# A change to a kernel

A Trainium2 kernel in raw Bass. Each change is traced through the code before it is run; then its result is given, and at the end why.

## The inputs

From the reference program:

~~~python
kernel_name = 'mk_adj_preln_d2_adj_r2_c246d4'
~~~

The reference program's inputs, by name, type and shape:

~~~text
x: float32 [32, 256, 512]
adj: float32 [256, 256]
L0_gnn_W_lang: float32 [512, 512]
L0_gnn_W_grav: float32 [512, 512]
L0_gnn_W_V: float32 [512, 512]
L0_gnn_W_O: float32 [512, 512]
L0_gnn_gate_logit: float32 []
L0_gnn_log_sigma: float32 []
L1_gnn_bias: float32 [512]
~~~

## The kernel

This version passes the check below.

~~~python
from contextlib import ExitStack
import concourse.bass as bass
from concourse import mybir
F32 = mybir.dt.float32
F32R = mybir.dt.float32r
ALU = mybir.AluOpType
ACT = mybir.ActivationFunctionType
P = 128
LN_EPS = 1e-5
EPS = 1e-8
def adjacency_block(nc, x, adj, w_lang_t, w_grav_t, w_v, w_o_t, gate_logit, log_sigma, bias, out):
    B, N, D = x.shape
    DC = D // P
    NC = N // P
    GP = 2
    C = GP * NC
    PAIRS = B // GP
    assert (D, N) == (512, 256) and PAIRS % 2 == 0 and PAIRS >= 4 and DC == C == 4
    x_pairs = x.rearrange("(p g) (k r) d -> p r (g k) d", g=GP, r=P)
    out_pairs = out.rearrange("(p g) (k r) d -> p r (g k) d", g=GP, r=P)
    with ExitStack() as ctx:
        def sb(name, shape, dt=F32):
            return ctx.enter_context(nc.sbuf_tensor(name, shape, dt))
        def hi_lo(name, shape):
            return [sb(name + "_hi", shape, F32R), sb(name + "_lo", shape, F32R)]
        def sem(name):
            return ctx.enter_context(nc.semaphore(name))
        ring = [ctx.enter_context(nc.psum_tensor(f"ring{j}", [P, 512], F32)) for j in range(3)]
        rows = ctx.enter_context(nc.psum_tensor("rows", [P, GP, N], F32))
        gram_l = [ctx.enter_context(nc.psum_tensor(f"gram_l{b}", [P, NC, N], F32)) for b in range(GP)]
        gram_g = [ctx.enter_context(nc.psum_tensor(f"gram_g{b}", [P, NC, N], F32)) for b in range(GP)]
        k_turned = gram_l
        PLACES = [(name, j) for name in ("zl_lo", "zg_lo", "x1_ready", "v_lo") for j in range(4)]
        TURNS_AND_OUTPUTS = [("hT_lo", 0), ("hT_lo", 1), ("out_ready", 0), ("hT_lo", 2), ("out_ready", 1), ("hT_lo", 3),
                             ("out_ready", 2), ("out_ready", 3)]
        PLACES += TURNS_AND_OUTPUTS
        assert len(PLACES) % 3 == 0
        def place_of(name, j):
            return PLACES.index((name, j))
        ident = sb("ident", [P, P])
        ones = sb("ones", [P, P])
        ones_r = sb("ones_r", [P, P], F32R)
        neg_half = sb("neg_half", [P, C])
        adj_raw = sb("adj_raw", [P, NC, N])
        mask = sb("mask", [P, NC, N])
        adj2 = hi_lo("adj2", [P, NC, N])
        bias_b = sb("bias_b", [P, D])
        scal = sb("scal", [P, 12])
        GATE, LSIG, E_GATE, SIGMA, DEN, W_L, W_G, TWO_S2, INV, NEG_INV = range(10)
        w_lang = hi_lo("w_lang", [P, DC, D])
        w_grav = hi_lo("w_grav", [P, DC, D])
        w_vo = hi_lo("w_vo", [P, DC, D])
        x_in = [sb(f"x_in{i}", [P, C, D]) for i in range(2)]
        x1 = sb("x1", [P, C, D])
        h = sb("h", [P, C, D])
        hT = hi_lo("hT", [P, DC, C * P])
        zl_parts = sb("zl_parts", [P, 2, DC, C * P], F32R)
        zg_parts = sb("zg_parts", [P, 2, DC, C * P], F32R)
        zl = [zl_parts[:, 1], zl_parts[:, 0]]
        zg = [zg_parts[:, 1], zg_parts[:, 0]]
        v = hi_lo("v", [P, C, D])
        kernels = sb("kernels", [P, 2 * GP, NC * N])
        kl = [kernels[:, b].rearrange("p (k n) -> p k n", k=NC) for b in range(GP)]
        kg = [kernels[:, GP + b].rearrange("p (k n) -> p k n", k=NC) for b in range(GP)]
        blocks_l = sb("blocks_l", [P, GP, 2, P])
        blocks_g = sb("blocks_g", [P, GP, 2, P])
        kT = [hi_lo(f"kT{b}", [P, NC, N]) for b in range(GP)]
        h1s = hi_lo("h1s", [P, C, D])
        sq_b = sb("sq_b", [P, GP, N])
        diag = hi_lo("diag", [P, C, P])
        unused = sb("unused", [P, 2, C, P], mybir.dt.bfloat16)
        def col(name, n=C, dt=F32):
            return sb("c_" + name, [P, n], dt)
        st0, st1 = sb("st0", [P, C, 6]), sb("st1", [P, C, 6])
        mv0, mv1 = sb("mv0", [P, C, 2]), sb("mv1", [P, C, 2])
        ve0, rs0, nm0 = col("ve0"), col("rs0"), col("nm0")
        ve1, rs1, nm1 = col("ve1"), col("rs1"), col("nm1")
        nrm2, nrm2c, rn, sq = col("nrm2"), col("nrm2c"), col("rn"), col("sq")
        rn_s = [col("rn_hi", dt=F32R), col("rn_lo", dt=F32R)]
        sq_s = [col("sq_hi", dt=F32R), col("sq_lo", dt=F32R)]
        sum_l, sum_g = col("sum_l"), col("sum_g")
        deg_l, degc_l, inv_l, fac_l = col("deg_l"), col("degc_l"), col("inv_l"), col("fac_l")
        degc_g, inv_g, fac_g = col("degc_g"), col("inv_g"), col("fac_g")
        raw_lang = kernels
        raw_v = x_in[1]
        raw_grav = raw_o = x1
        wv_s, wo_s = v, h1s
        names = """wait_carrier ld_x_0 ld_x_1 ld_x_2 ld_x_3 x_moved ld_adj ld_small ld_lang_0 ld_lang_1 ld_lang_2 ld_lang_3 ld_grav ld_wv ld_wo st_out_0 st_out_1 st_out_2 st_out_3
            c_ident c_ones c_mask c_adj2 c_exp c_col c_lang_hi c_lang_lo c_grav_hi c_grav_lo
            c_wv_hi c_wv_lo c_wo_hi c_wo_lo mm_wvo c_vo_hi c_vo_lo
            stat0 var0 rstd0 norm0 h_ready mm_t hT_hi hT_lo
            mm_zl zl_hi zl_lo mm_zg zg_hi zg_lo mm_v v_hi v_lo
            mm_gl blocks_l_out mm_fix_l fixed_l dg_l nrm_c rn_ready rn_split diag_l mm_bcl kl_mask kl_sum
            mm_gg blocks_g_out mm_fix_g fixed_g dg_g sq_split diag_g mm_bcg sqb y_lin y_dist kg_exp kg_sum
            col_l col_g kg_scaled k_ready mm_kt kT_hi kT_lo
            mm_o x1_ready stat1 var1 rstd1 norm1 h1_f h1_hi h1_lo x1_bias mm_l out_ready""".split()
        S = {n: sem(n) for n in names}
        def after(eng, name, per, p, n):
            value = per * p + n
            if isinstance(value, int) and value <= 0:
                return
            eng.wait_ge(S[name], value)
        def standing_alone(eng):
            eng.sem_inc(S["wait_carrier"], 1)
        f = lambda t: t.bitcast(F32)
        def pairs(eng, one_pair):
            one_pair(0, 0, first=True)
            with eng.Fori(0, (PAIRS - 2) // 2) as turn:
                one_pair(2 * turn + 1, 1)
                one_pair(2 * turn + 2, 0)
            one_pair(PAIRS - 1, 1, last=True)
        def ring_bank(name, j):
            return ring[place_of(name, j) % 3]
        block = ctx.enter_context(nc.Block())
        @block.sync
        def _(sp):
            def load(p, par, c):
                sp.dma_start(x_in[par][:, c, :], x_pairs[p][:, c, :]).then_inc(S[f"ld_x_{c}"], 16)
            for c in range(C):
                load(0, 0, c)
            by_rows = lambda w: w.rearrange("(c r) e -> r c e", r=P)
            for j in range(DC):
                e = slice(j * P, (j + 1) * P)
                sp.dma_start(raw_lang[:, :, e], by_rows(w_lang_t)[:, :, e]).then_inc(S[f"ld_lang_{j}"], 16)
            sp.dma_start(raw_grav[:], by_rows(w_grav_t)).then_inc(S["ld_grav"], 16)
            sp.dma_start(raw_v[:], by_rows(w_v)).then_inc(S["ld_wv"], 16)
            sp.dma_start(adj_raw[:], by_rows(adj)).then_inc(S["ld_adj"], 16)
            sp.wait_ge(S["c_grav_lo"], 1)
            sp.dma_start(raw_o[:], by_rows(w_o_t)).then_inc(S["ld_wo"], 16)
            sp.wait_ge(S["c_wv_lo"], 1)
            for c in range(C):
                load(1, 1, c)
            def store(q, c):
                after(sp, "out_ready", C, q + 1, c + 1)
                sp.dma_start(out_pairs[q][:, c, :], x1[:, c, :]).then_inc(S[f"st_out_{c}"], 16)
            def one_pair(p, par, first=False, last=False):
                if not first:
                    for c in range(C):
                        if not last:
                            after(sp, "x_moved", C, p - 1, c + 1)
                            load(p + 1, 1 - par, c)
                    for c in range(C):
                        store(p - 1, c)
            pairs(sp, one_pair)
            for c in range(C):
                store(PAIRS - 1, c)
            for c in range(C):
                sp.wait_ge(S[f"st_out_{c}"], 16 + 16 * PAIRS)
        @block.tensor
        def _(pe):
            def product(dst, lhs, rhs, terms, then=None):
                todo = [(lhs(a, t), rhs(b, t)) for t in range(terms) for a, b in ((0, 0), (0, 1), (1, 0))]
                for n, (l, r) in enumerate(todo):
                    mm = pe.matmul(dst, l, r, start=(n == 0), stop=(n == len(todo) - 1))
                if then is not None:
                    mm.then_inc(S[then], 1)
            def bank(reader, j, p, prior=None):
                place = place_of(reader, j)
                name, j = PLACES[(place - 3) % len(PLACES)]
                ahead = {"hT_lo": 1, "x1_ready": -1}.get(name, 0)
                if prior is not None:
                    after(pe, *prior)
                else:
                    after(pe, name, 4, p + ahead - (place < 3), j + 1)
                return ring[place % 3]
            def turn_h_chunk(p, j, prior=None):
                if j == 0:
                    after(pe, "h_ready", C, p + 1, C)
                dst = bank("hT_lo", j, p, prior)
                for c in range(C):
                    mm = pe.transpose(dst[:, c * P:(c + 1) * P], h[:, c, j * P:(j + 1) * P], ident[:])
                mm.then_inc(S["mm_t"], 1)
            def project_z(p, reader, w, done, split=None):
                for j in range(DC):
                    dst = bank(reader, j, p)
                    if split is not None:
                        pe.wait_ge(S[split], j + 1)
                    product(dst[:], lambda a, t: w[a][:, t, j * P:(j + 1) * P], lambda b, t: hT[b][:, t, :], DC, done)
            def project_v(p, js, first):
                for j in js:
                    dst = bank("v_lo", j, p, ("c_vo_lo", 0, 0, DC) if first and j < 3 else None)
                    product(dst[:], lambda a, t: hT[a][:, t, j * P:(j + 1) * P], lambda b, t: w_vo[b][:, t, :], DC, "mm_v")
            def gram(dst, z, parts, b, done):
                c = NC * b
                product(dst[b][:, 0, :], lambda a, t: z[a][:, t, c * P:(c + 1) * P],
                        lambda a, t: z[a][:, t, b * N:(b + 1) * N], DC)
                for t in range(DC):
                    mm = pe.matmul(dst[b][:, 1, :], z[0][:, t, (c + 1) * P:(c + 2) * P],
                                   parts[:, :, t, (c + 1) * P:(c + 2) * P], start=(t == 0), stop=(t == DC - 1))
                mm.then_inc(S[done], 1)
            def mirror(p, dst, blocks, copied, done):
                for b in range(GP):
                    after(pe, copied, GP, p, b + 1)
                    pe.matmul(dst[b][:, 1, P:2 * P], blocks[:, b, 1, :], ident[:], is_transpose=True,
                              start=False, stop=True, skip_group_check=True)
                    pe.transpose(dst[b][:, 1, 0:P], blocks[:, b, 0, :], ident[:]).then_inc(S[done], 1)
            def spread(done):
                for a in range(2):
                    mm = pe.matmul(rows[:].rearrange("p a n -> p (a n)"), ones_r[:], diag[a][:].rearrange("p c r -> p (c r)"),
                                   start=(a == 0), stop=(a == 1))
                mm.then_inc(S[done], 1)
            def turn_k(q, bs=range(GP)):
                for b in bs:
                    after(pe, "k_ready", GP, q, b + 1)
                    for m in range(NC):
                        for k in range(NC):
                            mm = pe.transpose(k_turned[b][:, m, k * P:(k + 1) * P], kl[b][:, k, m * P:(m + 1) * P], ident[:])
                    mm.then_inc(S["mm_kt"], 1)
            def attend(p, prior=None, js=range(C)):
                for j in js:
                    b, k = divmod(j, NC)
                    dst = bank("x1_ready", j, p, prior if j < 3 else None)
                    after(pe, "kT_lo", GP, p - 1, b + 1)
                    product(dst[:], lambda a, t: kT[b][a][:, t, k * P:(k + 1) * P], lambda a, t: v[a][:, NC * b + t, :], NC, "mm_o")
            def convolve_chunk(p, j, prior=None):
                b, m = divmod(j, NC)
                dst = bank("out_ready", j, p, prior)
                after(pe, "h1_lo", C, p - 1, NC * (b + 1))
                product(dst[:], lambda a, t: adj2[a][:, t, m * P:(m + 1) * P], lambda a, t: h1s[a][:, NC * b + t, :], NC, "mm_l")
            def one_pair(p, par, first=False, last=False):
                after(pe, "hT_lo", DC, p, DC)
                if first:
                    project_z(p, "zl_lo", w_lang, "mm_zl", "c_lang_lo")
                    pe.wait_ge(S["c_grav_lo"], 1)
                    project_z(p, "zg_lo", w_grav, "mm_zg")
                    pe.wait_ge(S["c_wv_lo"], 1)
                    pe.wait_ge(S["c_wo_lo"], 1)
                    for j in range(DC):
                        dst = bank("x1_ready", j, p, ("c_vo_lo", 0, 0, 1) if j == 3 else None)
                        product(dst[:], lambda a, t: wv_s[a][:, t, j * P:(j + 1) * P], lambda b, t: wo_s[b][:, t, :], DC, "mm_wvo")
                else:
                    project_z(p, "zl_lo", w_lang, "mm_zl")
                    turn_k(p - 1)
                    project_z(p, "zg_lo", w_grav, "mm_zg")
                    attend(p)
                after(pe, "zl_lo", DC, p, DC)
                for b in range(GP):
                    gram(gram_l, zl, zl_parts, b, "mm_gl")
                after(pe, "zg_lo", DC, p, DC)
                for b in range(GP):
                    after(pe, "y_lin", GP, p - 1, b + 1)
                    gram(gram_g, zg, zg_parts, b, "mm_gg")
                mirror(p, gram_l, blocks_l, "blocks_l_out", "mm_fix_l")
                project_v(p, (0,), first)
                mirror(p, gram_g, blocks_g, "blocks_g_out", "mm_fix_g")
                project_v(p, (1,), first)
                after(pe, "diag_l", 2, p, 2)
                spread("mm_bcl")
                project_v(p, (2,), first)
                after(pe, "kl_sum", C, p, C)
                after(pe, "diag_g", 2, p, 2)
                spread("mm_bcg")
                project_v(p, (3,), first)
                for name, j in TURNS_AND_OUTPUTS:
                    if name == "hT_lo" and not last:
                        turn_h_chunk(p, j, ("v_lo", C, p, C) if first and j == 3 else None)
                    if name == "out_ready" and not first:
                        convolve_chunk(p, j, ("v_lo", C, p, C) if last and j in (1, 2) else None)
            pe.wait_ge(S["c_ident"], 2)
            for j in range(C):
                turn_h_chunk(-1, j)
            pe.wait_ge(S["c_ones"], 3)
            pairs(pe, one_pair)
            for b in range(GP):
                turn_k(PAIRS - 1, (b,))
                attend(PAIRS, ("out_ready", C, PAIRS - 1, C), (NC * b, NC * b + 1))
            for j in range(C):
                convolve_chunk(PAIRS, j, None if j == 3 else ("x1_ready", C, PAIRS - 1, 2 if j == 0 else C))
        @block.scalar
        def _(act):
            def round_hi(dst, src, done):
                act.activation(dst, src, ACT.Copy).then_inc(S[done], 1)
            def split_hi(p, made, place, dst, done, js=range(4)):
                for j in js:
                    after(act, made, 4, p, j + 1)
                    round_hi(dst[0][:, j, :], ring_bank(place, j)[:], done)
            def normalise_h(p, par):
                after(act, "norm0", 1, p, 1)
                after(act, "mm_t", DC, p - 1, DC)
                if not (isinstance(p, int) and p < 2):
                    after(act, "h1_lo", C, p - 2, C)
                for c in range(C):
                    act.activation(h[:, c, :], x_in[par][:, c, :], ACT.Relu, bias=nm0[:, c:c + 1],
                                   scale=rs0[:, c:c + 1]).then_inc(S["h_ready"], 1)
            def normalise_h1(q, cs=range(C), half=0):
                after(act, "norm1", 1, q, half + 1)
                for c in cs:
                    act.activation(h1s[0][:, c, :], x1[:, c, :], ACT.Relu, bias=nm1[:, c:c + 1],
                                   scale=rs1[:, c:c + 1]).then_inc(S["h1_hi"], 1)
            def copy_blocks(p, g, blocks, made, done):
                for b in range(GP):
                    after(act, made, GP, p, b + 1)
                    act.activation(blocks[:, b].rearrange("p a n -> p (a n)"),
                                   g[b][:].rearrange("p k n -> p (k n)")[:, P:3 * P], ACT.Copy).then_inc(S[done], 1)
            def copy_sq_rows(p):
                after(act, "mm_bcg", 1, p, 1)
                act.activation(sq_b[:], rows[:], ACT.Copy).then_inc(S["sqb"], 1)
            def gauss(q, b):
                after(act, "y_dist", C, q, NC * (b + 1))
                act.activation(kg[b][:], kg[b][:], ACT.Exp, scale=scal[:, NEG_INV:NEG_INV + 1]).then_inc(S["kg_exp"], 1)
            def scale_g(q, b):
                after(act, "col_g", 3 * GP, q, 3 * (b + 1))
                for k in range(NC):
                    c = NC * b + k
                    act.activation(kg[b][:, k, :], kg[b][:, k, :], ACT.Copy, scale=fac_g[:, c:c + 1]).then_inc(S["kg_scaled"], 1)
            def kernel_hi(q, bs=range(GP)):
                for b in bs:
                    after(act, "mm_kt", GP, q, b + 1)
                    round_hi(kT[b][0][:], k_turned[b][:], "kT_hi")
            normalise_h(0, 0)
            split_hi(0, "mm_t", "hT_lo", hT, "hT_hi")
            act.wait_ge(S["ld_small"], 48)
            act.activation(scal[:, E_GATE:E_GATE + 1], scal[:, GATE:GATE + 1], ACT.Exp, scale=-1.0).then_inc(S["c_exp"], 1)
            act.activation(scal[:, SIGMA:SIGMA + 1], scal[:, LSIG:LSIG + 1], ACT.Exp).then_inc(S["c_exp"], 1)
            act.wait_ge(S["ld_grav"], 16)
            round_hi(w_grav[0][:], raw_grav[:], "c_grav_hi")
            def one_pair(p, par, first=False, last=False):
                q = p - 1
                if first:
                    split_hi(p, "mm_zl", "zl_lo", zl, "zl_hi", (0, 1))
                    act.wait_ge(S["ld_wv"], 16)
                    round_hi(wv_s[0][:], raw_v[:], "c_wv_hi")
                    split_hi(p, "mm_zl", "zl_lo", zl, "zl_hi", (2, 3))
                    act.wait_ge(S["ld_wo"], 16)
                    round_hi(wo_s[0][:], raw_o[:], "c_wo_hi")
                    split_hi(p, "mm_zg", "zg_lo", zg, "zg_hi")
                    split_hi(0, "mm_wvo", "x1_ready", w_vo, "c_vo_hi")
                    copy_blocks(p, gram_l, blocks_l, "mm_gl", "blocks_l_out")
                    copy_blocks(p, gram_g, blocks_g, "mm_gg", "blocks_g_out")
                else:
                    gauss(q, 0)
                    gauss(q, 1)
                    split_hi(p, "mm_zl", "zl_lo", zl, "zl_hi", (0,))
                    scale_g(q, 0)
                    split_hi(p, "mm_zl", "zl_lo", zl, "zl_hi", (1,))
                    scale_g(q, 1)
                    split_hi(p, "mm_zl", "zl_lo", zl, "zl_hi", (2, 3))
                    kernel_hi(q)
                    split_hi(p, "mm_zg", "zg_lo", zg, "zg_hi")
                    copy_blocks(p, gram_l, blocks_l, "mm_gl", "blocks_l_out")
                    normalise_h1(q)
                    copy_blocks(p, gram_g, blocks_g, "mm_gg", "blocks_g_out")
                split_hi(p, "mm_v", "v_lo", v, "v_hi", (0, 1))
                if not last:
                    normalise_h(p + 1, 1 - par)
                split_hi(p, "mm_v", "v_lo", v, "v_hi", (2,))
                copy_sq_rows(p)
                split_hi(p, "mm_v", "v_lo", v, "v_hi", (3,))
                if not last:
                    split_hi(p + 1, "mm_t", "hT_lo", hT, "hT_hi")
            pairs(act, one_pair)
            last_pair = PAIRS - 1
            gauss(last_pair, 0)
            gauss(last_pair, 1)
            scale_g(last_pair, 0)
            kernel_hi(last_pair, (0,))
            scale_g(last_pair, 1)
            kernel_hi(last_pair, (1,))
            for b in range(GP):
                normalise_h1(last_pair, (NC * b, NC * b + 1), half=b)
        @block.vector
        def _(dve):
            def rest_lo(dst, src, hi, done):
                dve.tensor_tensor(dst, src, f(hi), ALU.subtract).then_inc(S[done], 1)
            def split_lo(p, made, place, dst, done, js=range(4)):
                for j in js:
                    after(dve, made, 4, p, j + 1)
                    rest_lo(dst[1][:, j, :], ring_bank(place, j)[:], dst[0][:, j, :], done)
            def statistics(src, st, made, cs):
                for c in cs:
                    dve.bn_stats(st[:, c, :], src[:, c, :]).then_inc(S[made], 1)
            def load_statistics(p, par, cs):
                for c in cs:
                    after(dve, f"ld_x_{c}", 16, p, 16)
                    statistics(x_in[par], st0, "stat0", (c,))
            def mean_variance(p, st, mv, made, var, cs=range(C)):
                after(dve, made, C, p, cs[-1] + 1)
                standing_alone(dve)
                for c in cs:
                    dve.bn_aggr(mv[:, c, :], st[:, c, :]).then_inc(S[var], 1)
            def shift(p, mv, rs, nm, rstd, norm, cs=range(C), half=0):
                after(dve, rstd, 2, p, 2 * half + 2)
                at = slice(cs[0], cs[-1] + 1)
                dve.scalar_tensor_tensor(out=nm[:, at], in0=mv[:, at, 0], scalar=-1.0, in1=rs[:, at],
                                         op0=ALU.mult, op1=ALU.mult).then_inc(S[norm], 1)
            def complete(p, g, blocks, made, done):
                for b in range(GP):
                    after(dve, made, GP, p, b + 1)
                    block_11 = g[b][:, 1, P:2 * P]
                    dve.tensor_tensor(block_11, block_11, blocks[:, b, 1, :], ALU.add).then_inc(S[done], 1)
            def diagonals(p, kind, g, dst, made, done):
                for b in range(GP):
                    after(dve, made, GP, p, b + 1)
                    for k in range(NC):
                        c = NC * b + k
                        dve.tensor_tensor_reduce(unused[:, kind, c, :], g[b][:, k, k * P:(k + 1) * P], ident[:], 1.0, 0.0,
                                                 ALU.mult, ALU.add, dst[:, c:c + 1]).then_inc(S[done], 1)
            def mask_cosine(p, b):
                dve.scalar_tensor_tensor(out=kl[b][:], in0=gram_l[b][:], scalar=0.0, in1=mask[:],
                                         op0=ALU.max, op1=ALU.mult).then_inc(S["kl_mask"], 1)
            def sum_cosine(p):
                after(dve, "mm_bcl", 1, p, 1)
                for c in range(C):
                    b, k = divmod(c, NC)
                    after(dve, "kl_mask", GP, p, b + 1)
                    dve.tensor_tensor_reduce(kl[b][:, k, :], kl[b][:, k, :], rows[:, b, :], 1.0, 0.0,
                                             ALU.mult, ALU.add, sum_l[:, c:c + 1]).then_inc(S["kl_sum"], 1)
            def factor_l(p):
                n = 4
                after(dve, "kl_sum", C, p, C)
                dve.tensor_tensor(deg_l[:], rn[:], sum_l[:], ALU.mult).then_inc(S["col_l"], 1)
                after(dve, "col_l", n, p, 1)
                dve.tensor_scalar(degc_l[:], deg_l[:], EPS, None, ALU.max).then_inc(S["col_l"], 1)
                after(dve, "col_l", n, p, 2)
                dve.reciprocal(inv_l[:], degc_l[:]).then_inc(S["col_l"], 1)
                after(dve, "col_l", n, p, 3)
                dve.scalar_tensor_tensor(out=fac_l[:], in0=inv_l[:], scalar=scal[:, W_L:W_L + 1], in1=rn[:],
                                         op0=ALU.mult, op1=ALU.mult).then_inc(S["col_l"], 1)
            def distance(q, b):
                after(dve, "sqb", 1, q, 1)
                for k in range(NC):
                    ins = dve.scalar_tensor_tensor(out=kg[b][:, k, :], in0=gram_g[b][:, k, :], scalar=-2.0, in1=sq_b[:, b, :],
                                                   op0=ALU.mult, op1=ALU.add)
                ins.then_inc(S["y_lin"], 1)
                after(dve, "y_lin", GP, q, b + 1)
                for k in range(NC):
                    c = NC * b + k
                    dve.tensor_scalar(kg[b][:, k, :], kg[b][:, k, :], sq[:, c:c + 1], 0.0, ALU.add, ALU.max).then_inc(S["y_dist"], 1)
            def sum_gauss(q, b):
                after(dve, "kg_exp", GP, q, b + 1)
                cs = slice(NC * b, NC * b + NC)
                for k in range(NC):
                    c = NC * b + k
                    dve.tensor_tensor_reduce(kg[b][:, k, :], kg[b][:, k, :], mask[:, k, :], 1.0, 0.0,
                                             ALU.mult, ALU.add, sum_g[:, c:c + 1]).then_inc(S["kg_sum"], 1)
                n = 3 * GP
                after(dve, "kg_sum", C, q, NC * (b + 1))
                dve.tensor_scalar(degc_g[:, cs], sum_g[:, cs], EPS, None, ALU.max).then_inc(S["col_g"], 1)
                after(dve, "col_g", n, q, 3 * b + 1)
                dve.reciprocal(inv_g[:, cs], degc_g[:, cs]).then_inc(S["col_g"], 1)
                after(dve, "col_g", n, q, 3 * b + 2)
                dve.tensor_scalar(fac_g[:, cs], inv_g[:, cs], scal[:, W_G:W_G + 1], None, ALU.mult).then_inc(S["col_g"], 1)
            def mix(q, b):
                after(dve, "col_l", 4, q, 4)
                for k in range(NC):
                    c = NC * b + k
                    after(dve, "kg_scaled", C, q, c + 1)
                    ins = dve.scalar_tensor_tensor(out=kl[b][:, k, :], in0=kl[b][:, k, :], scalar=fac_l[:, c:c + 1],
                                                   in1=kg[b][:, k, :], op0=ALU.mult, op1=ALU.add)
                ins.then_inc(S["k_ready"], 1)
            def kernel_lo(q, bs=range(GP)):
                for b in bs:
                    after(dve, "kT_hi", GP, q, b + 1)
                    rest_lo(kT[b][1][:], k_turned[b][:], kT[b][0][:], "kT_lo")
            def residual(q, cs=range(C)):
                for c in cs:
                    after(dve, "mm_o", C, q, c + 1)
                    after(dve, "x_moved", C, q, c + 1)
                    dve.tensor_tensor(x1[:, c, :], x1[:, c, :], ring_bank("x1_ready", c)[:], ALU.add).then_inc(S["x1_ready"], 1)
                    after(dve, "x1_ready", C, q, c + 1)
                    statistics(x1, st1, "stat1", (c,))
            def affine_h1(q, cs=range(C), half=0):
                after(dve, "norm1", 1, q, half + 1)
                for c in cs:
                    dve.tensor_scalar(h[:, c, :], x1[:, c, :], rs1[:, c:c + 1], nm1[:, c:c + 1],
                                      ALU.mult, ALU.add).then_inc(S["h1_f"], 1)
            def split_h1(q, cs=range(C)):
                for c in cs:
                    after(dve, "h1_f", C, q, c + 1)
                    after(dve, "h1_hi", C, q, c + 1)
                    dve.scalar_tensor_tensor(out=h1s[1][:, c, :], in0=h[:, c, :], scalar=0.0, in1=f(h1s[0][:, c, :]),
                                             op0=ALU.max, op1=ALU.subtract).then_inc(S["h1_lo"], 1)
            def finish(q, cs=range(C)):
                for c in cs:
                    after(dve, "x1_bias", C, q, c + 1)
                    after(dve, "mm_l", C, q, c + 1)
                    dve.tensor_tensor(x1[:, c, :], x1[:, c, :], ring_bank("out_ready", c)[:], ALU.add).then_inc(S["out_ready"], 1)
            dve.sem_inc(S["out_ready"], C)
            for c in range(C):
                dve.sem_inc(S[f"st_out_{c}"], 16)
            dve.memset(ones[:], 1.0).then_inc(S["c_ones"], 1)
            dve.memset(neg_half[:], -0.5).then_inc(S["c_ones"], 1)
            dve.wait_ge(S["c_ones"], 1)
            dve.tensor_copy(ones_r[:], ones[:]).then_inc(S["c_ones"], 1)
            for c in range(C):
                dve.wait_ge(S[f"ld_x_{c}"], 16)
                statistics(x_in[0], st0, "stat0", (c,))
            mean_variance(0, st0, mv0, "stat0", "var0")
            shift(0, mv0, rs0, nm0, "rstd0", "norm0")
            for j in range(DC):
                e = slice(j * P, (j + 1) * P)
                dve.wait_ge(S[f"ld_lang_{j}"], 16)
                dve.tensor_copy(w_lang[0][:, :, e], raw_lang[:, :, e]).then_inc(S["c_lang_hi"], 1)
                dve.wait_ge(S["c_lang_hi"], j + 1)
                rest_lo(w_lang[1][:, :, e], raw_lang[:, :, e], w_lang[0][:, :, e], "c_lang_lo")
            split_lo(0, "hT_hi", "hT_lo", hT, "hT_lo")
            dve.wait_ge(S["c_grav_hi"], 1)
            rest_lo(w_grav[1][:], raw_grav[:], w_grav[0][:], "c_grav_lo")
            dve.wait_ge(S["ld_adj"], 16)
            squares = blocks_g[:].rearrange("p b a n -> p b (a n)")
            dve.tensor_tensor(squares, adj_raw[:], adj_raw[:], ALU.mult).then_inc(S["c_adj2"], 1)
            dve.wait_ge(S["c_adj2"], 1)
            dve.tensor_copy(adj2[0][:], squares).then_inc(S["c_adj2"], 1)
            dve.wait_ge(S["c_adj2"], 2)
            rest_lo(adj2[1][:], squares, adj2[0][:], "c_adj2")
            s = lambda i: scal[:, i:i + 1]
            dve.wait_ge(S["c_exp"], 2)
            steps = [
                lambda: dve.tensor_scalar(s(DEN), s(E_GATE), 1.0, None, ALU.add),
                lambda: dve.reciprocal(s(W_L), s(DEN)),
                lambda: dve.tensor_scalar(s(W_G), s(W_L), -1.0, 1.0, ALU.mult, ALU.add),
                lambda: dve.scalar_tensor_tensor(out=s(TWO_S2), in0=s(SIGMA), scalar=2.0, in1=s(SIGMA), op0=ALU.mult, op1=ALU.mult),
                lambda: dve.reciprocal(s(INV), s(TWO_S2)),
                lambda: dve.tensor_scalar(s(NEG_INV), s(INV), -1.0, None, ALU.mult),
            ]
            for n, step in enumerate(steps):
                step().then_inc(S["c_col"], 1)
                dve.wait_ge(S["c_col"], n + 1)
            def one_pair(p, par, first=False, last=False):
                q = p - 1
                if first:
                    split_lo(p, "zl_hi", "zl_lo", zl, "zl_lo", (0, 1))
                    dve.wait_ge(S["c_wv_hi"], 1)
                    rest_lo(wv_s[1][:], raw_v[:], wv_s[0][:], "c_wv_lo")
                    split_lo(p, "zl_hi", "zl_lo", zl, "zl_lo", (2, 3))
                    dve.wait_ge(S["c_wo_hi"], 1)
                    rest_lo(wo_s[1][:], raw_o[:], wo_s[0][:], "c_wo_lo")
                    split_lo(p, "zg_hi", "zg_lo", zg, "zg_lo")
                    split_lo(0, "c_vo_hi", "x1_ready", w_vo, "c_vo_lo")
                    load_statistics(1, 1, range(C))
                    mean_variance(1, st0, mv0, "stat0", "var0")
                    shift(1, mv0, rs0, nm0, "rstd0", "norm0")
                    dve.wait_ge(S["c_mask"], 2)
                else:
                    distance(q, 0)
                    distance(q, 1)
                    split_lo(p, "zl_hi", "zl_lo", zl, "zl_lo", (0,))
                    sum_gauss(q, 0)
                    sum_gauss(q, 1)
                    split_lo(p, "zl_hi", "zl_lo", zl, "zl_lo", (1,))
                    mix(q, 0)
                    mix(q, 1)
                    split_lo(p, "zl_hi", "zl_lo", zl, "zl_lo", (2, 3))
                    kernel_lo(q)
                    split_lo(p, "zg_hi", "zg_lo", zg, "zg_lo", (0, 1))
                    if not last:
                        load_statistics(p + 1, 1 - par, (0, 1))
                    split_lo(p, "zg_hi", "zg_lo", zg, "zg_lo", (2,))
                    if not last:
                        load_statistics(p + 1, 1 - par, (2, 3))
                        mean_variance(p + 1, st0, mv0, "stat0", "var0")
                    split_lo(p, "zg_hi", "zg_lo", zg, "zg_lo", (3,))
                    if not last:
                        shift(p + 1, mv0, rs0, nm0, "rstd0", "norm0")
                    residual(q)
                    mean_variance(q, st1, mv1, "stat1", "var1")
                    shift(q, mv1, rs1, nm1, "rstd1", "norm1")
                    affine_h1(q)
                    split_h1(q, (0,))
                complete(p, gram_l, blocks_l, "mm_fix_l", "fixed_l")
                diagonals(p, 0, gram_l, nrm2, "fixed_l", "dg_l")
                if not first:
                    split_h1(q, (1,))
                for b in range(GP):
                    mask_cosine(p, b)
                complete(p, gram_g, blocks_g, "mm_fix_g", "fixed_g")
                diagonals(p, 1, gram_g, sq, "fixed_g", "dg_g")
                if not first:
                    split_h1(q, (2, 3))
                split_lo(p, "v_hi", "v_lo", v, "v_lo", (0,))
                sum_cosine(p)
                split_lo(p, "v_hi", "v_lo", v, "v_lo", (1,))
                factor_l(p)
                split_lo(p, "v_hi", "v_lo", v, "v_lo", (2,))
                if last:
                    distance(p, 0)
                    distance(p, 1)
                split_lo(p, "v_hi", "v_lo", v, "v_lo", (3,))
                if last:
                    sum_gauss(p, 0)
                    mix(p, 0)
                    finish(q, (0, 1))
                    sum_gauss(p, 1)
                    finish(q, (2,))
                    mix(p, 1)
                    finish(q, (3,))
                else:
                    for name, j in TURNS_AND_OUTPUTS:
                        if name == "hT_lo":
                            split_lo(p + 1, "hT_hi", "hT_lo", hT, "hT_lo", (j,))
                        elif not first:
                            finish(q, (j,))
            pairs(dve, one_pair)
            last_pair = PAIRS - 1
            kernel_lo(last_pair, (0,))
            kernel_lo(last_pair, (1,))
            half = [(0, 1), (2, 3)]
            residual(last_pair, half[0])
            mean_variance(last_pair, st1, mv1, "stat1", "var1", half[0])
            residual(last_pair, (2,))
            shift(last_pair, mv1, rs1, nm1, "rstd1", "norm1", half[0], 0)
            residual(last_pair, (3,))
            mean_variance(last_pair, st1, mv1, "stat1", "var1", half[1])
            affine_h1(last_pair, half[0], 0)
            split_h1(last_pair, half[0])
            shift(last_pair, mv1, rs1, nm1, "rstd1", "norm1", half[1], 1)
            affine_h1(last_pair, half[1], 1)
            split_h1(last_pair, half[1])
            finish(last_pair)
        @block.gpsimd
        def _(pool):
            def rstd(p, mv, ve, rs, var, done, cs=range(C), half=0):
                at = slice(cs[0], cs[-1] + 1)
                after(pool, var, C, p, cs[-1] + 1)
                standing_alone(pool)
                pool.tensor_scalar(ve[:, at], mv[:, at, 1], LN_EPS, None, ALU.add).then_inc(S[done], 1)
                after(pool, done, 2, p, 2 * half + 1)
                pool.tensor_tensor(rs[:, at], ve[:, at], neg_half[:, at], ALU.pow).then_inc(S[done], 1)
            def diagonal_tiles(p, src, parts, split, done, tiles_used, pair):
                standing_alone(pool)
                pool.tensor_copy(parts[0][:], src[:]).then_inc(S[split], 1)
                after(pool, split, 2, p, 1)
                pool.tensor_tensor(parts[1][:], src[:], f(parts[0][:]), ALU.subtract).then_inc(S[split], 1)
                after(pool, tiles_used, 1, pair, 1)
                for a in range(2):
                    after(pool, split, 2, p, a + 1)
                    pool.tensor_tensor(diag[a][:], ident[:].unsqueeze(1).broadcast_to([P, C, P]),
                                       f(parts[a][:]).unsqueeze(2).broadcast_to([P, C, P]), ALU.mult).then_inc(S[done], 1)
            def add_bias(q, cs=range(C)):
                for c in cs:
                    after(pool, "h1_lo", C, q, c + 1)
                    pool.tensor_tensor(x1[:, c, :], x1[:, c, :], bias_b[:], ALU.add).then_inc(S["x1_bias"], 1)
            def inverse_norms(p):
                after(pool, "dg_l", C, p, C)
                standing_alone(pool)
                pool.tensor_scalar(nrm2c[:], nrm2[:], EPS * EPS, None, ALU.max).then_inc(S["nrm_c"], 1)
                after(pool, "nrm_c", 1, p, 1)
                after(pool, "col_l", 4, p - 1, 4)
                pool.tensor_tensor(rn[:], nrm2c[:], neg_half[:], ALU.pow).then_inc(S["rn_ready"], 1)
                after(pool, "rn_ready", 1, p, 1)
                diagonal_tiles(p, rn, rn_s, "rn_split", "diag_l", "mm_bcg", p - 1)
            def move_x(q, par):
                for c in range(C):
                    after(pool, f"st_out_{c}", 16, q, 16)
                    if c == 0:
                        after(pool, "h_ready", C, q, C)
                    standing_alone(pool)
                    pool.tensor_copy(x1[:, c, :], x_in[par][:, c, :]).then_inc(S["x_moved"], 1)
            pool.dma_start(scal[:, GATE:GATE + 1], gate_logit.to_broadcast([P, 1])).then_inc(S["ld_small"], 16)
            pool.dma_start(scal[:, LSIG:LSIG + 1], log_sigma.to_broadcast([P, 1])).then_inc(S["ld_small"], 16)
            pool.dma_start(bias_b[:], bias.unsqueeze(0).broadcast_to([P, D])).then_inc(S["ld_small"], 16)
            pool.memset(ident[:], 0.0).then_inc(S["c_ident"], 1)
            pool.wait_ge(S["c_ident"], 1)
            pool.affine_select(out=ident[:], in_=ident[:], compare_op=ALU.not_equal, fill=1.0, base=0,
                               pattern=[[-1, P]], channel_multiplier=1).then_inc(S["c_ident"], 1)
            pool.wait_ge(S["c_ones"], 2)
            rstd(0, mv0, ve0, rs0, "var0", "rstd0")
            pool.wait_ge(S["ld_adj"], 16)
            for k in range(NC):
                pool.affine_select(out=mask[:, k, :], in_=adj_raw[:, k, :], compare_op=ALU.not_equal, fill=0.0,
                                   base=k * P, pattern=[[-1, N]], channel_multiplier=1).then_inc(S["c_mask"], 1)
            def one_pair(p, par, first=False, last=False):
                q = p - 1
                if not first:
                    move_x(q, 1 - par)
                if not last:
                    rstd(p + 1, mv0, ve0, rs0, "var0", "rstd0")
                if not first:
                    rstd(q, mv1, ve1, rs1, "var1", "rstd1")
                inverse_norms(p)
                after(pool, "dg_g", C, p, C)
                diagonal_tiles(p, sq, sq_s, "sq_split", "diag_g", "mm_bcl", p)
                if not first:
                    add_bias(q)
            pairs(pool, one_pair)
            move_x(PAIRS - 1, 1)
            for b in range(GP):
                rstd(PAIRS - 1, mv1, ve1, rs1, "var1", "rstd1", (NC * b, NC * b + 1), half=b)
            add_bias(PAIRS - 1)
def kernel(**inputs):
    import numpy as _np
    import concourse.bacc as _bacc
    from concourse.bass_utils import run_bass_kernel_spmd as _run
    arrays = {
        "x": inputs["x"],
        "adj": inputs["adj"],
        "w_lang_t": _np.asarray(inputs["L0_gnn_W_lang"]).T,
        "w_grav_t": _np.asarray(inputs["L0_gnn_W_grav"]).T,
        "w_v": inputs["L0_gnn_W_V"],
        "w_o_t": _np.asarray(inputs["L0_gnn_W_O"]).T,
        "gate_logit": _np.asarray(inputs["L0_gnn_gate_logit"]).reshape(1, 1),
        "log_sigma": _np.asarray(inputs["L0_gnn_log_sigma"]).reshape(1, 1),
        "bias": inputs["L1_gnn_bias"],
    }
    nc = _bacc.Bacc("TRN2", target_bir_lowering=False, num_devices=1)
    arrays = {name: _np.ascontiguousarray(a) for name, a in arrays.items()}
    args = [nc.dram_tensor("in_" + name, a.shape, F32, kind="ExternalInput").ap() for name, a in arrays.items()]
    out = nc.dram_tensor("out", arrays["x"].shape, F32, kind="ExternalOutput").ap()
    adjacency_block(nc, *args, out)
    r = _run(nc, [{"in_" + name: a for name, a in arrays.items()}], core_ids=[0])
    return r.results[0]["out"]
~~~

## The check

Each version is built for the chip and then run in the instruction-level simulator with its race detector on. The run must end, and the outputs must be finite and agree with the reference within bounds. A version can fail by a data race, a semaphore race, a deadlock, NaN or inf, wrong values, a read of memory that it has not written, or a refusal by the build. The simulator fills memory that was never written with NaN and refuses most reads of bytes that still belong to an earlier tile.

## Change 1, to the kernel above

~~~diff
--- before.py
+++ after.py
@@ -33,7 +33,8 @@
         PLACES = [(name, j) for name in ("zl_lo", "zg_lo", "x1_ready", "v_lo") for j in range(4)]
         TURNS_AND_OUTPUTS = [("hT_lo", 0), ("hT_lo", 1), ("out_ready", 0), ("hT_lo", 2), ("out_ready", 1), ("hT_lo", 3),
                              ("out_ready", 2), ("out_ready", 3)]
-        PLACES += TURNS_AND_OUTPUTS
+        H_TURNED = {0: gram_l[0], 1: gram_l[1], 3: gram_l[0]}
+        PLACES += [place for place in TURNS_AND_OUTPUTS if place[0] != "hT_lo" or place[1] not in H_TURNED]
         assert len(PLACES) % 3 == 0
         def place_of(name, j):
             return PLACES.index((name, j))
@@ -110,7 +111,22 @@
                 one_pair(2 * turn + 2, 0)
             one_pair(PAIRS - 1, 1, last=True)
         def ring_bank(name, j):
-            return ring[place_of(name, j) % 3]
+            if name == "hT_lo" and j in H_TURNED:
+                return H_TURNED[j][:].rearrange("p k n -> p (k n)")
+            return ring[place_of(name, j) % 3][:]
+        flat = lambda bank: bank[:].rearrange("p k n -> p (k n)")
+        LAST = {
+            ("x1_ready", 0): (flat(gram_g[0]), ("y_lin", GP, PAIRS - 1, 1)),
+            ("x1_ready", 1): (flat(gram_g[1]), ("y_lin", GP, PAIRS - 1, 2)),
+            ("x1_ready", 2): (ring_bank("out_ready", 1), ("out_ready", C, PAIRS - 1, 2)),
+            ("x1_ready", 3): (ring_bank("out_ready", 2), ("out_ready", C, PAIRS - 1, 3)),
+            ("out_ready", 0): (ring_bank("out_ready", 3), ("out_ready", C, PAIRS - 1, 4)),
+            ("out_ready", 1): (flat(rows), ("sqb", 1, PAIRS - 1, 1)),
+            ("out_ready", 2): (flat(gram_l[0]), ("kT_lo", GP, PAIRS - 1, 1)),
+            ("out_ready", 3): (flat(gram_l[1]), ("kT_lo", GP, PAIRS - 1, 2)),
+        }
+        def result_bank(name, j, p):
+            return LAST[name, j][0] if isinstance(p, int) and p == PAIRS - 1 else ring_bank(name, j)
         block = ctx.enter_context(nc.Block())
         @block.sync
         def _(sp):
@@ -162,11 +178,16 @@
                     after(pe, *prior)
                 else:
                     after(pe, name, 4, p + ahead - (place < 3), j + 1)
-                return ring[place % 3]
+                return ring[place % 3][:]
             def turn_h_chunk(p, j, prior=None):
                 if j == 0:
                     after(pe, "h_ready", C, p + 1, C)
-                dst = bank("hT_lo", j, p, prior)
+                if j in H_TURNED:
+                    if j == 3:
+                        after(pe, "hT_lo", DC, p + 1, 1)
+                    dst = ring_bank("hT_lo", j)
+                else:
+                    dst = bank("hT_lo", j, p, prior)
                 for c in range(C):
                     mm = pe.transpose(dst[:, c * P:(c + 1) * P], h[:, c, j * P:(j + 1) * P], ident[:])
                 mm.then_inc(S["mm_t"], 1)
@@ -175,11 +196,11 @@
                     dst = bank(reader, j, p)
                     if split is not None:
                         pe.wait_ge(S[split], j + 1)
-                    product(dst[:], lambda a, t: w[a][:, t, j * P:(j + 1) * P], lambda b, t: hT[b][:, t, :], DC, done)
+                    product(dst, lambda a, t: w[a][:, t, j * P:(j + 1) * P], lambda b, t: hT[b][:, t, :], DC, done)
             def project_v(p, js, first):
                 for j in js:
                     dst = bank("v_lo", j, p, ("c_vo_lo", 0, 0, DC) if first and j < 3 else None)
-                    product(dst[:], lambda a, t: hT[a][:, t, j * P:(j + 1) * P], lambda b, t: w_vo[b][:, t, :], DC, "mm_v")
+                    product(dst, lambda a, t: hT[a][:, t, j * P:(j + 1) * P], lambda b, t: w_vo[b][:, t, :], DC, "mm_v")
             def gram(dst, z, parts, b, done):
                 c = NC * b
                 product(dst[b][:, 0, :], lambda a, t: z[a][:, t, c * P:(c + 1) * P],
@@ -206,17 +227,21 @@
                         for k in range(NC):
                             mm = pe.transpose(k_turned[b][:, m, k * P:(k + 1) * P], kl[b][:, k, m * P:(m + 1) * P], ident[:])
                     mm.then_inc(S["mm_kt"], 1)
-            def attend(p, prior=None, js=range(C)):
+            def last_bank(name, j):
+                dst, read = LAST[name, j]
+                after(pe, *read)
+                return dst
+            def attend(p, js=range(C)):
                 for j in js:
                     b, k = divmod(j, NC)
-                    dst = bank("x1_ready", j, p, prior if j < 3 else None)
+                    dst = last_bank("x1_ready", j) if isinstance(p, int) and p == PAIRS else bank("x1_ready", j, p)
                     after(pe, "kT_lo", GP, p - 1, b + 1)
-                    product(dst[:], lambda a, t: kT[b][a][:, t, k * P:(k + 1) * P], lambda a, t: v[a][:, NC * b + t, :], NC, "mm_o")
+                    product(dst, lambda a, t: kT[b][a][:, t, k * P:(k + 1) * P], lambda a, t: v[a][:, NC * b + t, :], NC, "mm_o")
             def convolve_chunk(p, j, prior=None):
                 b, m = divmod(j, NC)
-                dst = bank("out_ready", j, p, prior)
+                dst = last_bank("out_ready", j) if isinstance(p, int) and p == PAIRS else bank("out_ready", j, p, prior)
                 after(pe, "h1_lo", C, p - 1, NC * (b + 1))
-                product(dst[:], lambda a, t: adj2[a][:, t, m * P:(m + 1) * P], lambda a, t: h1s[a][:, NC * b + t, :], NC, "mm_l")
+                product(dst, lambda a, t: adj2[a][:, t, m * P:(m + 1) * P], lambda a, t: h1s[a][:, NC * b + t, :], NC, "mm_l")
             def one_pair(p, par, first=False, last=False):
                 after(pe, "hT_lo", DC, p, DC)
                 if first:
@@ -227,7 +252,7 @@
                     pe.wait_ge(S["c_wo_lo"], 1)
                     for j in range(DC):
                         dst = bank("x1_ready", j, p, ("c_vo_lo", 0, 0, 1) if j == 3 else None)
-                        product(dst[:], lambda a, t: wv_s[a][:, t, j * P:(j + 1) * P], lambda b, t: wo_s[b][:, t, :], DC, "mm_wvo")
+                        product(dst, lambda a, t: wv_s[a][:, t, j * P:(j + 1) * P], lambda b, t: wo_s[b][:, t, :], DC, "mm_wvo")
                 else:
                     project_z(p, "zl_lo", w_lang, "mm_zl")
                     turn_k(p - 1)
@@ -253,9 +278,9 @@
                 project_v(p, (3,), first)
                 for name, j in TURNS_AND_OUTPUTS:
                     if name == "hT_lo" and not last:
-                        turn_h_chunk(p, j, ("v_lo", C, p, C) if first and j == 3 else None)
+                        turn_h_chunk(p, j)
                     if name == "out_ready" and not first:
-                        convolve_chunk(p, j, ("v_lo", C, p, C) if last and j in (1, 2) else None)
+                        convolve_chunk(p, j, ("v_lo", C, p, C - 1) if last and j == 3 else None)
             pe.wait_ge(S["c_ident"], 2)
             for j in range(C):
                 turn_h_chunk(-1, j)
@@ -263,9 +288,9 @@
             pairs(pe, one_pair)
             for b in range(GP):
                 turn_k(PAIRS - 1, (b,))
-                attend(PAIRS, ("out_ready", C, PAIRS - 1, C), (NC * b, NC * b + 1))
+                attend(PAIRS, (NC * b, NC * b + 1))
             for j in range(C):
-                convolve_chunk(PAIRS, j, None if j == 3 else ("x1_ready", C, PAIRS - 1, 2 if j == 0 else C))
+                convolve_chunk(PAIRS, j)
         @block.scalar
         def _(act):
             def round_hi(dst, src, done):
@@ -273,7 +298,7 @@
             def split_hi(p, made, place, dst, done, js=range(4)):
                 for j in js:
                     after(act, made, 4, p, j + 1)
-                    round_hi(dst[0][:, j, :], ring_bank(place, j)[:], done)
+                    round_hi(dst[0][:, j, :], ring_bank(place, j), done)
             def normalise_h(p, par):
                 after(act, "norm0", 1, p, 1)
                 after(act, "mm_t", DC, p - 1, DC)
@@ -365,7 +390,7 @@
             def split_lo(p, made, place, dst, done, js=range(4)):
                 for j in js:
                     after(dve, made, 4, p, j + 1)
-                    rest_lo(dst[1][:, j, :], ring_bank(place, j)[:], dst[0][:, j, :], done)
+                    rest_lo(dst[1][:, j, :], ring_bank(place, j), dst[0][:, j, :], done)
             def statistics(src, st, made, cs):
                 for c in cs:
                     dve.bn_stats(st[:, c, :], src[:, c, :]).then_inc(S[made], 1)
@@ -456,7 +481,7 @@
                 for c in cs:
                     after(dve, "mm_o", C, q, c + 1)
                     after(dve, "x_moved", C, q, c + 1)
-                    dve.tensor_tensor(x1[:, c, :], x1[:, c, :], ring_bank("x1_ready", c)[:], ALU.add).then_inc(S["x1_ready"], 1)
+                    dve.tensor_tensor(x1[:, c, :], x1[:, c, :], result_bank("x1_ready", c, q), ALU.add).then_inc(S["x1_ready"], 1)
                     after(dve, "x1_ready", C, q, c + 1)
                     statistics(x1, st1, "stat1", (c,))
             def affine_h1(q, cs=range(C), half=0):
@@ -474,7 +499,7 @@
                 for c in cs:
                     after(dve, "x1_bias", C, q, c + 1)
                     after(dve, "mm_l", C, q, c + 1)
-                    dve.tensor_tensor(x1[:, c, :], x1[:, c, :], ring_bank("out_ready", c)[:], ALU.add).then_inc(S["out_ready"], 1)
+                    dve.tensor_tensor(x1[:, c, :], x1[:, c, :], result_bank("out_ready", c, q), ALU.add).then_inc(S["out_ready"], 1)
             dve.sem_inc(S["out_ready"], C)
             for c in range(C):
                 dve.sem_inc(S[f"st_out_{c}"], 16)
~~~

### Trace

1. Hunks in order.
- `H_TURNED` sends hT chunks 0 and 3 to gram_l[0] and chunk 1 to gram_l[1]. `PLACES` shrinks from 24 to 21.
- `ring_bank` returns APs. `flat`, `LAST` and `result_bank` are new and cover gram_g, rows, gram_l and ring banks for the tail.
- `bank` returns `[:]`. `turn_h_chunk` branches and adds a wait on hT_lo for j == 3.
- `project_z`, `project_v` and wvo pass `dst` bare.
- `attend` and `convolve_chunk` use `last_bank` when p == PAIRS.
- In `one_pair` on PE, the priors for hT 3 (first) and out 1, 2 (last) go; out 3 (last) gets v_lo C-1. The tail priors go.
- ACT and DVE splits drop `[:]`; `residual` and `finish` use `result_bank`.

2. Place table. zl is 0-3, zg 4-7, x1 8-11, v 12-15, out0 16, hT2 17, out1 18, out2 19, out3 20. That is 21, so the assert holds. Banks mod 3: zl 0,1,2,0; zg 1,2,0,1; x1 2,0,1,2; v 0,1,2,0; out0 1; hT2 2; out1 0; out2 1; out3 2. PE issues in the same order, since hT0, hT1 and hT3 no longer use the ring. `place_of` is never called for a removed key: both callers test `H_TURNED` first.

3. Middle pair p, the wait of each place against the previous user of its bank.
- zl0 waits out1 of the earlier pair, 4(p-1)+2. `finish(p-2, 1)` brings out_ready to 4+4(p-2)+2, the same number. zl1 and zl2 wait on out2 and out3 likewise.
- x1_3 waits x1_ready 4(p-1)+1, and v0-v2 wait 4(p-1)+2 to +4. v3 waits v_lo 4p+1.
- out0 waits v_lo 4p+2, hT2 waits 4p+3, out1 waits 4p+4. out2 waits out_ready 4p+1. out3 waits hT_lo 4(p+1)+3.
Every wait names the true last reader, and those DVE readers had waited for the ACT reader first (v_hi, hT_hi).

4. Does the end of a middle pair hang? DVE order is hT0, hT1, finish0, hT2, finish1, hT3, finish2, finish3. PE order is hT0, hT1, out0, hT2, out1, hT3, out2, out3. hT3 needs hT_lo 1 of the new pair, which needs only mm_t 1. out2 needs finish0, whose predecessors hT0 and hT1 need mm_t 1 and 2. out3 needs hT_lo 3, before finish1. No wait points forward into a blocked item.

5. May hT0 overwrite gram_l[0] at the end of pair p? The readers of its gram in p are copy_blocks, complete, diagonals and mask_cosine. The mirror waited for blocks_l_out. `spread("mm_bcl")` waited diag_l, which hangs on dg_l. `after(pe, "kl_sum", C, p, C)` stands before project_v 3, and `sum_cosine` waits kl_mask for both b. All reads are behind PE, for gram_l[1] as well.

6. hT3 reuses gram_l[0]: `after(pe, "hT_lo", DC, p + 1, 1)` means DVE has read chunk 0, itself after hT_hi 1, so ACT has too. For the opening call p = -1 and the wait is 1. DVE reaches that split after loads and pool work that need no PE, so no cycle. Next writers of gram_l: `turn_k(p-1)` or, in pair 0, `gram`, both behind `after(pe, "hT_lo", DC, p, DC)`. That closes the reuse. Collisions within a bank are excluded as well, since hT1 sits in another bank while hT0 is read.

7. Pair 0. Initial hT2 uses ring[2] with wait 4·(-1)+3 = -1, skipped; nothing precedes it. wvo j=0..2 wait zg_lo 2, 3, 4; j=3 waits c_vo_lo 1 (x1_0 and x1_3 are both bank 2). v0-v2 wait c_vo_lo 4, v3 waits v_lo 1. hT2 waits v_lo 3. hT3 lost its v_lo prior but left that bank.

8. Pair 1: zl0 waits out_ready 2, already met by the initial 4, yet bank 0 was last read as v3 of pair 0. Is that read ordered? PE first waits hT_lo 8, and DVE issues the v3 split before all four of these hT splits. The Trainium skill calls the VectorE queue strict FIFO; the increment attached to a later DVE instruction therefore follows the earlier read. y_lin already depends on this: only the k=1 instruction increments it. zl1 (v1) is behind v_lo 3, and zl2 (hT2) behind hT_lo 8.

9. Last pair L = PAIRS-1, hT skipped. out0 waits v_lo 4L+2, out1 v_lo 4L+4, out2 out_ready 4L+1. out3 has bank 2, last used by v2: the prior is v_lo 4L+3, right. DVE does v3, sum_gauss 0, mix 0, then finish (0,1). Besides DVE's own earlier col_l, mix 0 needs only ACT's scale_g. PE then runs out2 and out3, so finish 2 and 3 are met; no cycle.

10. Tail, `LAST` entry by entry.
- x1_0 and x1_1 in gram_g: y_lin 2L+1 and 2L+2 follow `distance`, the last reader; copy_blocks was waited for by the mirror.
- x1_2 in bank 0 (out1): `finish(L-1, 1)` gives 4+4(L-1)+2 = 4L+2, as waited. x1_3 in bank 1: 4L+3. out0 in bank 2: 4L+4.
- out1 in rows: sqb L+1 follows copy_sq_rows; sum_cosine's reads were behind kl_sum.
- out2 and out3 in gram_l: kT_lo 2L+1 and 2L+2 follow both readers of k_turned.
All eight banks differ, so no later result falls on an unread one.

11. Did the removed priors guard other data? attend reads v of pair L: its kT_lo wait comes from a DVE instruction after all v splits, and PE already waited v_lo 4L+4 for out1. h1s is rewritten only after norm1 of L, hence after mm_o of L, issued behind the pair's convolutions. turn_k(L, (1,)) needs mix 1, already ahead on DVE. The tail does not hang: kernel_lo 1 needs turn_k 1, which follows attend 0, 1, needing only kernel_lo 0.

12. Do readers pick the same banks? `result_bank` tests `isinstance(p, int) and p == PAIRS - 1`: loop q is an expression, the last pair's q is L-1, only tail q is L. PE's p == PAIRS pairs with it, and mm_o and mm_l counts match (4L+j+1).

13. Legality: each flattened tensor is 2·256 fp32 = 2 KiB, one bank, [128, 512] contiguous. PE writes it; ACT and DVE read it with one PSUM input per instruction. `product` opens with start, and `gram` restarts the bits of each region after the fp32 transposes.

14. Weighing: no fault found. The riskiest new access is hT chunk 0 into gram_l[0], closed by `after(pe, "kl_sum", C, p, C)`; next is zl0 of pair 1 on bank 0, closed by the hT_lo wait and DVE order. The forecast is a pass.

Verdict before the run: it passes the check (chance of passing: 94 in 100).

### Result

The version passed the check.

## Why change 1 passed

A near version failed with a data race:

~~~text
PsumBankConflict: PSUM bank conflict (core 0): DVE READ(ring1) and the earlier PE WRITE(ring1) both use PSUM bank 1, partitions 0-31, and nothing orders them: the earlier instruction is PE instruction #4714 and engine DVE is only synchronized with PE instructions through #4702.
Prior Instruction I-1698 :  PE Matmult out=[dt.float32@ring1_set:[[512, 128], [1, 512]]] in=[dt.float32r@h1s_hi_set+1536:[[2048, 128], [1, 512]], dt.float32r@adj2_lo_set+256:[[512, 128], [1, 128]]] start_tensor_calc=False stop_tensor_calc=True tile_size=(128, 128) tile_position=(0, 0)  update:S[mm_l]++1
[cut]
~~~

From that version to this one (the hunks that bear on the fault; 4 others are left out):

~~~diff
--- before.py
+++ after.py
@@ -115,4 +115,17 @@
                 return H_TURNED[j][:].rearrange("p k n -> p (k n)")
             return ring[place_of(name, j) % 3][:]
+        flat = lambda bank: bank[:].rearrange("p k n -> p (k n)")
+        LAST = {
+            ("x1_ready", 0): (flat(gram_g[0]), ("y_lin", GP, PAIRS - 1, 1)),
+            ("x1_ready", 1): (flat(gram_g[1]), ("y_lin", GP, PAIRS - 1, 2)),
+            ("x1_ready", 2): (ring_bank("out_ready", 1), ("out_ready", C, PAIRS - 1, 2)),
+            ("x1_ready", 3): (ring_bank("out_ready", 2), ("out_ready", C, PAIRS - 1, 3)),
+            ("out_ready", 0): (ring_bank("out_ready", 3), ("out_ready", C, PAIRS - 1, 4)),
+            ("out_ready", 1): (flat(rows), ("sqb", 1, PAIRS - 1, 1)),
+            ("out_ready", 2): (flat(gram_l[0]), ("kT_lo", GP, PAIRS - 1, 1)),
+            ("out_ready", 3): (flat(gram_l[1]), ("kT_lo", GP, PAIRS - 1, 2)),
+        }
+        def result_bank(name, j, p):
+            return LAST[name, j][0] if isinstance(p, int) and p == PAIRS - 1 else ring_bank(name, j)
         block = ctx.enter_context(nc.Block())
         @block.sync
@@ -215,15 +228,19 @@
                             mm = pe.transpose(k_turned[b][:, m, k * P:(k + 1) * P], kl[b][:, k, m * P:(m + 1) * P], ident[:])
                     mm.then_inc(S["mm_kt"], 1)
-            def attend(p, prior=None, js=range(C)):
+            def last_bank(name, j):
+                dst, read = LAST[name, j]
+                after(pe, *read)
+                return dst
+            def attend(p, js=range(C)):
                 for j in js:
                     b, k = divmod(j, NC)
-                    dst = bank("x1_ready", j, p, prior if j < 3 else None)
+                    dst = last_bank("x1_ready", j) if isinstance(p, int) and p == PAIRS else bank("x1_ready", j, p)
                     after(pe, "kT_lo", GP, p - 1, b + 1)
-                    product(dst[:], lambda a, t: kT[b][a][:, t, k * P:(k + 1) * P], lambda a, t: v[a][:, NC * b + t, :], NC, "mm_o")
+                    product(dst, lambda a, t: kT[b][a][:, t, k * P:(k + 1) * P], lambda a, t: v[a][:, NC * b + t, :], NC, "mm_o")
             def convolve_chunk(p, j, prior=None):
                 b, m = divmod(j, NC)
-                dst = bank("out_ready", j, p, prior)
+                dst = last_bank("out_ready", j) if isinstance(p, int) and p == PAIRS else bank("out_ready", j, p, prior)
                 after(pe, "h1_lo", C, p - 1, NC * (b + 1))
-                product(dst[:], lambda a, t: adj2[a][:, t, m * P:(m + 1) * P], lambda a, t: h1s[a][:, NC * b + t, :], NC, "mm_l")
+                product(dst, lambda a, t: adj2[a][:, t, m * P:(m + 1) * P], lambda a, t: h1s[a][:, NC * b + t, :], NC, "mm_l")
             def one_pair(p, par, first=False, last=False):
                 after(pe, "hT_lo", DC, p, DC)
@@ -272,7 +289,7 @@
             for b in range(GP):
                 turn_k(PAIRS - 1, (b,))
-                attend(PAIRS, ("out_ready", C, PAIRS - 1, C), (NC * b, NC * b + 1))
+                attend(PAIRS, (NC * b, NC * b + 1))
             for j in range(C):
-                convolve_chunk(PAIRS, j, None if j == 3 else ("x1_ready", C, PAIRS - 1, 2 if j == 0 else C))
+                convolve_chunk(PAIRS, j)
         @block.scalar
         def _(act):
@@ -483,5 +500,5 @@
                     after(dve, "x1_bias", C, q, c + 1)
                     after(dve, "mm_l", C, q, c + 1)
-                    dve.tensor_tensor(x1[:, c, :], x1[:, c, :], ring_bank("out_ready", c), ALU.add).then_inc(S["out_ready"], 1)
+                    dve.tensor_tensor(x1[:, c, :], x1[:, c, :], result_bank("out_ready", c, q), ALU.add).then_inc(S["out_ready"], 1)
             dve.sem_inc(S["out_ready"], C)
             for c in range(C):
~~~

The easiest place to break is the tail, where four results of `attend` and four of `convolve_chunk` follow closely. With 21 places, `out_ready` 0 and 2 both fall on ring1 (places 16 and 19).

In the near version the tail still passed `None if j == 3 else ("x1_ready", C, PAIRS - 1, 2 if j == 0 else C)`. Chunk 2 therefore waited for x1_ready and h1_lo, and not for `finish` to read chunk 0.

The message fits this. The write reads `h1s_hi_set+1536` (chunk 3) and `adj2_lo_set+256` (t=1, m=0), so b=1 and j=2. It is PE #4714, and DVE is synchronized only through #4702. Twelve instructions would be two products of six matmuls, so the DVE read is likely `finish` of chunk 0. Its instruction is cut.

In the starting kernel the 24 places put tail chunks 0 to 3 on banks 0, 2, 1 and 2. The one repeat, chunk 3, had prior `None`, so `bank` waited for out_ready of chunk 1.

Here `LAST` gives the eight tail results eight different banks, each after its previous reader: chunk 0 in ring2, and chunk 2 in gram_l[0] after kT_lo. `result_bank` makes `finish` read the same banks. The deciding rule, that a PE write and a DVE read of one bank must be ordered, comes from the message and the Trainium skill's PSUM page.

The trace in hindsight. The forecast was right. Step 10 decided it: eight distinct banks, each wait naming its last reader; recounted, they agree.

Step 2 says of `place_of` "both callers test `H_TURNED` first". `bank` calls it without a test; its caller `turn_h_chunk` tests. The conclusion stands.

Step 11 says `attend` 0 and 1 are "needing only kernel_lo 0". They also wait y_lin 2L+1 and 2L+2; `distance` raises these earlier on DVE, so no cycle arises.

Step 8 inferred from VectorE's FIFO queue that a later increment covers the earlier v3 read. The pass shows the simulator accepts that order; it settles nothing about the chip.

To carry over. When a change shortens a ring of PSUM banks, recompute the bank of every use with a hand-written wait, the tail included, and check that the wait names the last reader of that new bank.
